# A change to a kernel

A Trainium2 kernel in Tile for eight cores. Each change is traced through the code before it is run; then its result is given, and at the end why.

## The reference

~~~python
import numpy as np
import jax
import jax.numpy as jnp
def _softmax(x, axis=-1):
    return jax.nn.softmax(x, axis=axis)
def _gelu(x):
    return jax.nn.gelu(x, approximate=True)
def _silu(x):
    return jax.nn.silu(x)
def _sigmoid(x):
    return jax.nn.sigmoid(x)
def _layernorm(x, axis=-1, eps=1e-05):
    m = jnp.mean(x, axis=axis, keepdims=True)
    v = jnp.var(x, axis=axis, keepdims=True)
    return (x - m) / jnp.sqrt(v + eps)
def _scatter_add(tgt, idx, src, axis=0):
    return tgt.at[idx].add(src)
def _segment_sum(src, seg, n):
    return jax.ops.segment_sum(src, seg, n)
kernel_name = 'mk_prb_d1_jaxref_r4_fc8c6e'
def setup_float32(seed: int=0):
    np.random.seed(seed)
    _w = jnp.asarray
    def _L0_attn_setup():
        import jax, jax.numpy as jnp
        import numpy as np
        H = 16
        D_IN = 512
        D_H = D_IN // H
        key = jax.random.key(0)
        k1, k2, k3 = jax.random.split(key, 3)
        b, L = (2, 512)
        x = jax.random.normal(k1, (b, L, D_IN), dtype=jnp.float32)
        W_qkv = jax.random.normal(k2, (3 * D_IN, D_IN), dtype=jnp.float32) * D_IN ** (-0.5)
        W_o = jax.random.normal(k3, (D_IN, D_IN), dtype=jnp.float32) * D_IN ** (-0.5)
        return {'x': x, 'W_qkv': W_qkv, 'W_o': W_o}
    _L0_attn_in = _L0_attn_setup()
    def _L0_ffn_setup():
        import jax, jax.numpy as jnp
        import numpy as np
        EPS = 1e-06
        Q_B = 128.0
        def layer_norm(x):
            mean = jnp.mean(x, axis=-1, keepdims=True)
            var = jnp.var(x, axis=-1, keepdims=True)
            return (x - mean) / jnp.sqrt(var + EPS)
        def absmax_quant(x):
            gamma = jnp.max(jnp.abs(x), axis=-1, keepdims=True)
            x_hat = jnp.clip(x * Q_B / gamma, -Q_B + EPS, Q_B - EPS)
            return x_hat * gamma / Q_B
        def ternarize_weights(w):
            gamma = jnp.mean(jnp.abs(w))
            return jnp.sign(jnp.round(w / (gamma + EPS))) * gamma
        def bitlinear(x, w):
            xn = layer_norm(x)
            x_hat = xn + jax.lax.stop_gradient(absmax_quant(xn) - xn)
            w_hat = w + jax.lax.stop_gradient(ternarize_weights(w) - w)
            return jnp.einsum('bsd,od->bso', x_hat, w_hat)
        key = jax.random.key(0)
        k1, k2, k3 = jax.random.split(key, 3)
        B, S, D = (4, 512, 512)
        x = jax.random.normal(k1, (B, S, D), dtype=jnp.float32)
        w_fc = jax.random.normal(k2, (4 * D, D), dtype=jnp.float32) / np.sqrt(D)
        w_proj = jax.random.normal(k3, (D, 4 * D), dtype=jnp.float32) / np.sqrt(4 * D)
        return {'x': x, 'w_fc': w_fc, 'w_proj': w_proj}
    _L0_ffn_in = _L0_ffn_setup()
    _d = {'L0_attn_x': _L0_attn_in['x'], 'L0_attn_W_qkv': _L0_attn_in['W_qkv'], 'L0_attn_W_o': _L0_attn_in['W_o'], 'L0_ffn_w_fc': _L0_ffn_in['w_fc'], 'L0_ffn_w_proj': _L0_ffn_in['w_proj']}
    _x0 = _d['L0_attn_x']
    _d['L0_attn_x'] = jax.random.normal(jax.random.fold_in(jax.random.key(0), 1), (8, 1024, 512), dtype=_x0.dtype)
    del _x0
    return _d
def reference_float32(L0_attn_x, L0_attn_W_qkv, L0_attn_W_o, L0_ffn_w_fc, L0_ffn_w_proj):
    def _L0_attn_ref(x, W_qkv, W_o):
        import jax, jax.numpy as jnp
        import numpy as np
        H = 16
        D_IN = 512
        D_H = D_IN // H
        b, L, _ = x.shape
        qkv = jnp.einsum('bld,ed->ble', x, W_qkv)
        qkv = qkv.reshape(b, 3, H, L, D_H)
        Q, K, V = (qkv[:, 0], qkv[:, 1], qkv[:, 2])
        scores = jnp.einsum('bhqd,bhkd->bhqk', Q, K) * D_H ** (-0.5)
        attn = jax.nn.softmax(scores, axis=-1)
        out = jnp.einsum('bhqk,bhkd->bhqd', attn, V)
        out = out.transpose(0, 2, 1, 3).reshape(b, L, D_IN)
        return jnp.einsum('bld,ed->ble', out, W_o)
    def _L0_ffn_ref(x, w_fc, w_proj):
        import jax, jax.numpy as jnp
        import numpy as np
        EPS = 1e-06
        Q_B = 128.0
        def layer_norm(x):
            mean = jnp.mean(x, axis=-1, keepdims=True)
            var = jnp.var(x, axis=-1, keepdims=True)
            return (x - mean) / jnp.sqrt(var + EPS)
        def absmax_quant(x):
            gamma = jnp.max(jnp.abs(x), axis=-1, keepdims=True)
            x_hat = jnp.clip(x * Q_B / gamma, -Q_B + EPS, Q_B - EPS)
            return x_hat * gamma / Q_B
        def ternarize_weights(w):
            gamma = jnp.mean(jnp.abs(w))
            return jnp.sign(jnp.round(w / (gamma + EPS))) * gamma
        def bitlinear(x, w):
            xn = layer_norm(x)
            x_hat = xn + jax.lax.stop_gradient(absmax_quant(xn) - xn)
            w_hat = w + jax.lax.stop_gradient(ternarize_weights(w) - w)
            return jnp.einsum('bsd,od->bso', x_hat, w_hat)
        h = bitlinear(x, w_fc)
        h = jax.nn.gelu(h, approximate=False)
        return bitlinear(h, w_proj)
    x = L0_attn_x
    xn = _layernorm(x, axis=-1)
    x = x + _L0_attn_ref(xn, L0_attn_W_qkv, L0_attn_W_o) + _L0_ffn_ref(xn, L0_ffn_w_fc, L0_ffn_w_proj)
    return x
_drawn_inputs = setup_float32
def setup_float32(seed=0):
    import zlib
    import numpy as np
    out = dict(_drawn_inputs(seed))
    spreads = {}
    factors = {}
    for name, (base, spread) in spreads.items():
        noise = np.random.default_rng([zlib.crc32(name.encode()), seed]).standard_normal(out[name].shape)
        drawn = base * np.exp(spread * noise) if base else spread * noise
        out[name] = jnp.asarray(drawn.astype(out[name].dtype))
    for name, factor in factors.items():
        out[name] = (out[name] * factor).astype(out[name].dtype)
    return out
def setup_inputs():
    return {k: jnp.asarray(v).astype(jnp.bfloat16) for k, v in setup_float32(0).items()}
def reference(**inputs):
    out = reference_float32(**{k: v.astype(jnp.float32) for k, v in inputs.items()})
    return jax.tree.map(lambda v: v.astype(jnp.bfloat16), out)
~~~

## The kernel

This version passes the check below.

~~~python
from concourse import bass, mybir
from concourse.masks import make_identity
F32, BF16 = mybir.dt.float32, mybir.dt.bfloat16
AF, ALU, AX = mybir.ActivationFunctionType, mybir.AluOpType, mybir.AxisListType
ET = mybir.EngineType
ALL8 = [list(range(8))]
CORES = ("core_a", "core_b", "hbm")
def input_shard_spec():
    return {
        "L0_attn_x": (CORES, None, None),
        "L0_ffn_w_fc": (CORES, None),
        "L0_ffn_w_proj": (None, CORES),
    }
def kernel(tc, ins, outs):
    nc = tc.nc
    x, wqkv, wo = ins["L0_attn_x"], ins["L0_attn_W_qkv"], ins["L0_attn_W_o"]
    wfc, wproj, out = ins["L0_ffn_w_fc"], ins["L0_ffn_w_proj"], outs[0]
    S32 = 32 ** -0.5
    with (
        tc.sbuf_pool(name="per", bufs=1) as per,
        tc.sbuf_pool(name="ov", bufs=1) as ov,
        tc.sbuf_pool(name="wk", bufs=2) as wk,
        tc.psum_pool(name="ps", bufs=3) as ps,
        tc.psum_pool(name="pm", bufs=1) as pm,
        tc.tile_pool(name="dr", bufs=1, space=bass.MemoryType.DRAM) as dr,
        tc.manual_schedule(engines={ET.PE, ET.Activation, ET.DVE, ET.Pool, ET.SP}),
    ):
        x_sb = per.tile([128, 2, 4, 512], BF16, name="x_sb")
        xnT = per.tile([128, 4, 1024], BF16, name="xnT")
        s2b = per.tile([128, 1024], F32, name="s2b")
        woT = per.tile([128, 4, 512], BF16, name="woT")
        wfcA = per.tile([128, 8, 1024], BF16, name="wfcA")
        wpA = per.tile([128, 8, 1024], BF16, name="wpA")
        KT = per.tile([128, 12 * 342], BF16, name="KT")
        V33 = per.tile([128, 32, 4, 33], BF16, name="V33")
        O = per.tile([128, 8, 512], BF16, name="O")
        ident = per.tile([128, 128], BF16, name="ident")
        ones_b = per.tile([128, 128], BF16, name="ones_b")
        ones_f = per.tile([128, 128], F32, name="ones_f")
        mv = per.tile([128, 8, 2], F32, name="mv")
        r1 = per.tile([128, 8], F32, name="r1")
        nmr1 = per.tile([128, 8], F32, name="nmr1")
        s2 = per.tile([128, 8], F32, name="s2")
        s2p = per.tile([128, 2, 8], BF16, name="s2p")
        tmp8 = per.tile([128, 8], F32, name="tmp8")
        part = per.tile([128, 2], F32, name="part")
        partA = per.tile([128, 8, 2], F32, name="partA")
        psm = per.tile([128, 2], F32, name="psm")
        ngam = per.tile([128, 2], F32, name="ngam")
        thr = per.tile([128, 2], F32, name="thr")
        nthr = per.tile([128, 2], F32, name="nthr")
        eps5 = per.tile([128, 1], F32, name="eps5")
        m2 = per.tile([128, 4, 2], F32, name="m2")
        bq = per.tile([128, 4], F32, name="bq")
        negC = per.tile([128, 4], F32, name="negC")
        blk = per.tile([128, 4], BF16, name="blk")
        eps6 = per.tile([128, 1], F32, name="eps6")
        Rb = per.tile([128, 512], F32, name="Rb")
        off = [0]
        def early(shape, name, at=None):
            n = 2
            for s in shape[1:]:
                n *= s
            if at is not None:
                return ov.tile(shape, BF16, name=name, offset=at)
            t = ov.tile(shape, BF16, name=name, offset=off[0])
            off[0] += (n + 31) // 32 * 32
            return t
        wraw = early([128, 12, 512], "wraw")
        wT = early([128, 4, 1536], "wT")
        QN = early([128, 12 * 342], "QN")
        woraw = early([128, 4, 512], "woraw")
        wfraw = early([128, 2, 512], "wfraw")
        wpraw = early([128, 4, 256], "wpraw")
        wfT = early([128, 4, 256], "wfT")
        wpT = early([128, 2, 512], "wpT")
        wfq = early([128, 1024], "wfq", 8192)
        wpq = early([128, 1024], "wpq", 10240)
        Vc = early([128, 32, 128], "Vc", 0)
        sqs = early([128, 2, 1024], "sq")
        dg = early([128, 8, 128], "dg")
        vsb2 = [early([114, 1536], f"vsb{i}") for i in range(2)]
        xr = x[0].rearrange("(jh p a) d -> jh p a d", jh=2, a=4)
        wr = wqkv.rearrange("(et p) d -> p et d", p=128)
        nc.sync.dma_start(out=x_sb[:, 0, 0:2], in_=xr[0, :, 0:2])
        nc.scalar.dma_start(out=x_sb[:, 0, 2:4], in_=xr[0, :, 2:4])
        nc.sync.dma_start(out=wraw[:, 0:4], in_=wr[:, 0:4])
        nc.scalar.dma_start(out=wraw[:, 4:8], in_=wr[:, 4:8])
        nc.sync.dma_start(out=wraw[:, 8:12], in_=wr[:, 8:12])
        nc.sync.dma_start(out=x_sb[:, 1], in_=xr[1])
        nc.sync.dma_start(out=wfraw[:], in_=wfc.rearrange("(k p) d -> p k d", p=128))
        nc.sync.dma_start(out=wpraw[:], in_=wproj.rearrange("(k p) f -> p k f", p=128))
        nc.sync.dma_start(out=woraw[:], in_=wo.rearrange("(k p) d -> p k d", p=128))
        nc.scalar.preload_act_table_set("natural_log_exp_and_others")
        make_identity(nc, ident[:])
        nc.vector.memset(ones_b[:], 1.0)
        nc.vector.memset(ones_f[:], 1.0)
        nc.vector.memset(eps5[:], 1e-5)
        nc.vector.memset(blk[:], 0.0)
        for b in range(4):
            nc.vector.memset(blk[32 * b : 32 * b + 32, b : b + 1], 1.0)
        nc.vector.memset(eps6[:], 1e-6)
        nc.vector.memset(V33[:, :, :, 32:33], 1.0)
        early_ps = [True]
        mi_n, hold = [0], [False]
        def mi(shape, dt, name):
            if early_ps[0]:
                return ps.tile(shape, dt, name=name, tag="s")
            mi_n[0] += 1
            tag = "mb" if hold[0] or mi_n[0] % 2 else "ma"
            return pm.tile(shape, dt, name=name, tag=tag, bufs=1)
        def mm(o, l, r, st, sp):
            nc.tensor.matmul(o, lhsT=l, rhs=r, start=st, stop=sp)
        def copy(eng, o, i):
            if eng is nc.scalar:
                nc.scalar.activation(o, i, AF.Copy)
            else:
                eng.tensor_copy(o, i)
        xn_tiles = {}
        def ln_half(jh):
            c = slice(4 * jh, 4 * jh + 4)
            for a in range(4):
                st = wk.tile([128, 6], F32, name="bst")
                nc.vector.bn_stats(st[:], x_sb[:, jh, a])
                nc.vector.bn_aggr(mv[:, 4 * jh + a], st[:])
            v = mv[:, c, 1]
            nc.scalar.activation(tmp8[:, c], v, AF.Ln, bias=eps5[:])
            nc.scalar.activation(r1[:, c], tmp8[:, c], AF.Exp, scale=-0.5)
            nc.vector.scalar_tensor_tensor(nmr1[:, c], mv[:, c, 0], -1.0, r1[:, c], ALU.mult, ALU.mult)
            for a in range(4):
                t = 4 * jh + a
                xn = wk.tile([128, 512], BF16, name="xn", bufs=4)
                nc.vector.tensor_scalar(xn[:], x_sb[:, jh, a], r1[:, t : t + 1], nmr1[:, t : t + 1], ALU.mult, ALU.add)
                xn_tiles[jh, a] = xn
        def ln2():
            nc.vector.tensor_tensor(s2[:], r1[:], r1[:], ALU.mult)
            nc.vector.tensor_tensor(s2[:], s2[:], mv[:, :, 1], ALU.mult)
            nc.scalar.activation(s2[:], s2[:], AF.Ln, bias=eps6[:])
            nc.scalar.activation(s2[:], s2[:], AF.Exp, scale=-0.5)
            nc.vector.tensor_copy(s2p[:, 0], s2[:])
            nc.vector.tensor_tensor(s2p[:, 1], s2[:], s2p[:, 0], ALU.subtract)
        def s2bc(jh):
            p = mi([128, 4, 128], F32, "pmb")
            for i in range(2):
                d = dg[:, 4 * i : 4 * i + 4]
                nc.vector.tensor_tensor(d, ident[:].unsqueeze(1).to_broadcast([128, 4, 128]),
                                        s2p[:, i, 4 * jh : 4 * jh + 4].unsqueeze(2).to_broadcast([128, 4, 128]), ALU.mult)
                mm(p[:], ones_b[:], d, i == 0, i == 1)
            nc.vector.tensor_copy(s2b[:].rearrange("q (jh p a) -> q jh a p", jh=2, a=4)[:, jh], p[:])
        def xT(jh, a0, dst, engs, pool=None):
            p = mi([128, 2, 4, 128], BF16, "pmt")
            for i in range(2):
                for dc in range(4):
                    nc.tensor.transpose(p[:, i, dc], xn_tiles[jh, a0 + i][:, dc * 128 : dc * 128 + 128], ident[:])
            d = dst[:].rearrange("q dc (jh p a) -> q jh a dc p", jh=2, a=4)
            for i in range(2):
                copy(engs[i], d[:, jh, a0 + i], p[:, i])
        def wtrans(et0, eng):
            p = mi([128, 2, 4, 128], BF16, "pmw")
            for i in range(2):
                for dc in range(4):
                    nc.tensor.transpose(p[:, i, dc], wraw[:, et0 + i, dc * 128 : dc * 128 + 128], ident[:])
            copy(eng, wT[:].rearrange("q dc (et e) -> q et dc e", e=128)[:, et0 : et0 + 2], p[:])
        bounds = [0, 86, 171, 257, 342]
        qk_eng = [0]
        def qkproj(ch, et0, engs):
            t0, t1 = bounds[ch], bounds[ch + 1]
            n = t1 - t0
            p = mi([128, 2, 2, 86], F32, "pmq")
            for qk in range(2):
                for e in range(2):
                    for dc in range(4):
                        b = 341 * qk
                        mm(p[:, qk, e, :n], wT[:, dc, (et0 + e) * 128 : (et0 + e) * 128 + 128],
                           xnT[:, dc, b + t0 : b + t1], dc == 0, dc == 3)
            for qk, dst in ((0, QN), (1, KT)):
                d = dst[:].rearrange("q (t e) -> q e t", e=12)[:, et0 : et0 + 2, t0:t1]
                copy(engs[qk], d, p[:, qk, :, :n])
        def norms(ch):
            sq = sqs
            q, k = QN[:, 1024 * ch : 1024 * ch + 1024], KT[:, 4 + 1024 * ch : 1028 + 1024 * ch]
            nc.vector.tensor_tensor(sq[:, 0], q, q, ALU.mult)
            nc.vector.tensor_tensor(sq[:, 1], k, k, ALU.mult)
            p = mi([128, 2, 8, 4], F32, "pmn")
            for i in range(2):
                for t in range(8):
                    mm(p[:, i, t], sq[:, i, 128 * t : 128 * t + 128], blk[:], True, True)
            nm = wk.tile([128, 2], F32, name="nm", bufs=1)
            nc.vector.tensor_reduce(nm[:], p[:].rearrange("p i t b -> p i (t b)"), AX.X, ALU.max)
            dq = wk.tile([128, 2, 128], BF16, name="dq", bufs=1)
            for i in range(2):
                nc.vector.tensor_scalar(dq[:, i], ident[:], nm[:, i : i + 1], None, ALU.mult)
            p = mi([128, 2, 128], F32, "pmd")
            mm(p[:], ones_b[:], dq[:], True, True)
            nc.vector.tensor_reduce(m2[:, ch], p[:], AX.X, ALU.max)
            e = bq[:, ch : ch + 1]
            nc.vector.tensor_scalar(e, m2[:, ch, 0:1], m2[:, ch, 1:2], 1e-30, ALU.mult, ALU.add)
            nc.scalar.activation(e, e, AF.Ln)
            nc.scalar.activation(e, e, AF.Exp, scale=0.5)
            nc.vector.tensor_scalar(e, e, -1.02 * S32, 70.0, ALU.mult, ALU.add)
            nc.vector.tensor_scalar(negC[:, ch : ch + 1], e, 0.0, None, ALU.min)
        qd = {}
        QR = {}
        def qstore(ch):
            t = dr.tile([128, 1024], BF16, name=f"qd{ch}")
            nc.sync.dma_start(out=t[:], in_=QN[:, 1024 * ch : 1024 * ch + 1024])
            qd[ch] = t
        def qload(ch, qc):
            t = per.tile([128, 2, 1024], BF16, name="QR", bufs=4)
            src = qd[ch][:].rearrange("(a d) j -> d a j", a=4)
            for rg in range(4):
                nc.sync.dma_start(out=t[32 * rg : 32 * rg + 32], in_=src[:, 2 * qc : 2 * qc + 2])
            QR[ch, qc] = t
        vd = dr.tile([342, 1536], BF16, name="vd")
        vsbs = {}
        def vproj(vt, ec):
            if ec == 0:
                vsbs[vt] = vsb2[vt % 2]
            p = mi([114, 512], F32, "pmv")
            tk = 682 + 114 * vt
            for dc in range(4):
                mm(p[:], xnT[:, dc, tk : tk + 114], wT[:, dc, ec * 512 : ec * 512 + 512], dc == 0, dc == 3)
            nc.vector.tensor_copy(vsbs[vt][:, ec * 512 : ec * 512 + 512], p[:])
            if ec == 2:
                nc.sync.dma_start(out=vd[114 * vt : 114 * vt + 114], in_=vsbs[vt][:])
                h0, h1 = ((0, 10), (10, 20), (20, 32))[vt]
                vf = vd[:].flatten()[1024 : 1024 + 16384 * 32].rearrange("(hh p e) -> p hh e", p=128, e=128)
                nc.sync.dma_start(out=Vc[:, h0:h1], in_=vf[:, h0:h1])
                nc.gpsimd.tensor_copy(V33[:, h0:h1, :, 0:32], Vc[:, h0:h1].rearrange("q h (b d) -> q h b d", b=4))
        Pt = {}
        def step(segs):
            P = per.tile([128, 4, 512], BF16, name="P", bufs=6)
            w = 512 // len(segs)
            h0 = segs[0][1]
            for pair in range(2):
                s = ps.tile([128, 2, 512], F32, name="s", tag="s")
                for n, (c, h, half) in enumerate(segs):
                    q = QR[h // 4, min(c, 1)]
                    jq = 256 * (h % 4) + (128 if c == 3 else 0)
                    j = 4 + 256 * h + 128 * half
                    for i in range(2):
                        b = 2 * pair + i
                        sl = slice(32 * b, 32 * b + 32)
                        rhs = q[sl, :, jq : jq + 256] if c == 0 else q[sl, (0, 0, 1, 1)[c], jq : jq + w]
                        mm(s[:, i, n * w : n * w + w], KT[sl, j : j + 128], rhs, True, True)
                nc.scalar.activation(P[:, 2 * pair : 2 * pair + 2], s[:], AF.Exp, scale=S32, bias=negC[:, h0 // 4 : h0 // 4 + 1])
            for n, (c, h, half) in enumerate(segs):
                Pt[c, h, half] = (P, n * w, w)
        tiles_of = {0: (0, 1, 2, 3), 1: (4, 5), 2: (6,), 3: (7,)}
        def pv(c, hs):
            ts = tiles_of[c]
            p = mi([128, 4, 33], F32, "pmo")
            n = 0
            for h in hs:
                for i in range(len(ts)):
                    for half in range(2):
                        P, o, w = Pt[c, h, half]
                        for b in range(4):
                            mm(p[:, n], P[:, b, o + 128 * i : o + 128 * i + 128], V33[:, 2 * h + half, b],
                               half == 0 and b == 0, half == 1 and b == 3)
                    n += 1
            rl = wk.tile([128, 4, 1], F32, name="rl")
            nc.vector.reciprocal(rl[:, :n], p[:, :n, 32:33])
            if len(hs) == 1:
                o, q, l = O[:, ts[0] : ts[0] + n, 32 * hs[0] : 32 * hs[0] + 32], p[:, :n, 0:32], rl[:, :n]
            else:
                o = O[:, ts[0], 32 * hs[0] : 32 * hs[0] + 32 * n].rearrange("q (h d) -> q h d", h=n)
                q, l = p[:, :n, 0:32], rl[:, :n]
            nc.vector.tensor_tensor(o, q, l.to_broadcast([128, n, 32]), ALU.mult)
        hT = None
        def ffn1(ft, t2):
            r, k = ft // 2, ft % 2
            p = mi([128, 512], F32, "pmf")
            for dc in range(4):
                mm(p[:], wfcA[:, r, dc * 256 + 128 * k : dc * 256 + 128 * k + 128], xnT[:, dc, 512 * t2 : 512 * t2 + 512], dc == 0, dc == 3)
            nc.vector.tensor_tensor(hT[:, ft, 512 * t2 : 512 * t2 + 512], p[:], s2b[:, 512 * t2 : 512 * t2 + 512], ALU.mult)
        AA, VV = (nc.scalar, nc.scalar), (nc.vector, nc.vector)
        ln_half(0)
        for i in range(4):
            wtrans(2 * i, nc.scalar)
        xT(0, 0, xnT, VV)
        xT(0, 2, xnT, VV)
        for i in range(4, 6):
            wtrans(2 * i, nc.scalar)
        for i in range(6):
            qkproj(0, 2 * i, AA)
        ln_half(1)
        qstore(0)
        qload(0, 0)
        xT(1, 0, xnT, AA)
        xT(1, 2, xnT, AA)
        nc.vector.tensor_reduce(part[:, 0:1], wfraw[:], AX.XY, ALU.add, apply_absolute_value=True)
        nc.vector.tensor_reduce(part[:, 1:2], wpraw[:], AX.XY, ALU.add, apply_absolute_value=True)
        def g_exchange():
            with tc.collective(replica_groups=ALL8, shared_outs=[partA[:]], sems=1) as cc:
                (rv,) = cc.sems
                inc = cc.remote_dma_broadcast_einops(partA[:], part[:], remote_sem=rv, repeat="R p f -> S p R f")
                cc.wait_inc(rv, inc, acquire=[partA[:]])
        g_exchange()
        norms(0)
        def fc_trans():
            p = mi([128, 4, 2, 128], BF16, "pmx")
            for k in range(2):
                for dc in range(4):
                    nc.tensor.transpose(p[:, dc, k], wfraw[:, k, dc * 128 : dc * 128 + 128], ident[:])
            nc.vector.tensor_copy(wfT[:].rearrange("q dc (k f) -> q dc k f", k=2), p[:])
            p = mi([128, 2, 4, 128], BF16, "pmy")
            for k in range(2):
                for oc in range(4):
                    nc.tensor.transpose(p[:, k, oc], wpraw[:, oc, k * 128 : k * 128 + 128], ident[:])
            nc.vector.tensor_copy(wpT[:].rearrange("q k (oc o) -> q k oc o", oc=4), p[:])
        for ec in range(3):
            vproj(0, ec)
        def gamma():
            nc.vector.tensor_reduce(psm[:], partA[:].rearrange("p r f -> p f r"), AX.X, ALU.add)
            p = mi([128, 2], F32, "pmg")
            mm(p[:], ones_f[:], psm[:], True, True)
            nc.vector.tensor_scalar(ngam[:], p[:], -(2.0 ** -20), None, ALU.mult)
            nc.vector.tensor_scalar(thr[:], ngam[:], -0.5, 0.5e-6, ALU.mult, ALU.add)
            nc.vector.tensor_scalar(nthr[:], thr[:], -1.0, None, ALU.mult)
            for i, (raw, q, dst) in enumerate(((wfT, wfq, wfcA), (wpT, wpq, wpA))):
                flat = raw[:].rearrange("q a b -> q (a b)")
                pos = wk.tile([128, 1024], BF16, name="pos", bufs=1)
                nc.vector.tensor_scalar(pos[:], flat, thr[:, i : i + 1], None, ALU.is_gt)
                nc.vector.scalar_tensor_tensor(q[:], flat, nthr[:, i : i + 1], pos[:], ALU.is_lt, ALU.subtract)
                with tc.collective(replica_groups=ALL8, shared_outs=[dst[:]], sems=1) as cc:
                    (rv,) = cc.sems
                    inc = cc.remote_dma_broadcast_einops(dst[:], q[:], remote_sem=rv, repeat="R p f -> S p R f")
                    cc.wait_inc(rv, inc, acquire=[dst[:]])
        def wo_trans():
            for k0 in range(0, 4, 2):
                p = mi([128, 2, 4, 128], BF16, "pmz")
                for i in range(2):
                    for dc in range(4):
                        nc.tensor.transpose(p[:, i, dc], woraw[:, k0 + i, dc * 128 : dc * 128 + 128], ident[:])
                nc.vector.tensor_copy(woT[:].rearrange("q dc (k e) -> q k dc e", k=4)[:, k0 : k0 + 2], p[:])
        early_ps[0] = False
        fills = []
        F = lambda c, f: fills.append((c, f))
        F(900, fc_trans)
        F(100, gamma)
        for ch in range(1, 4):
            for i in range(6):
                F(750, lambda ch=ch, i=i: qkproj(ch, 2 * i, (VV, VV)[i % 2]))
            F(500, lambda ch=ch: (norms(ch), qstore(ch), qload(ch, 0)))
            if ch < 3:
                for ec in range(3):
                    F(1050, lambda ch=ch, ec=ec: vproj(ch, ec))
        F(100, ln2)
        for jh in range(2):
            F(600, lambda jh=jh: s2bc(jh))
        def start_late():
            nonlocal hT
            hT = ov.tile([128, 16, 1024], BF16, name="hT", offset=0)
        F(0, start_late)
        for t2 in range(2):
            for ft in range(16):
                F(1050, lambda ft=ft, t2=t2: ffn1(ft, t2))
        done = [0.0]
        def run_fill(target):
            while fills and done[0] < target:
                c, f = fills.pop(0)
                done[0] += c
                f()
        stepsA = [[(0, h, half)] for h in range(16) for half in range(2)]
        stepsB = [[(1, h, 0), (1, h, 1)] for h in range(16)]
        for c in (2, 3):
            stepsB += [[(c, h + i, half) for i in range(2) for half in range(2)] for h in range(0, 16, 2)]
        pend = []
        def after(segs):
            hs = [h for c, h, half in segs if half == 1]
            if hs:
                pend.append((segs[0][0], hs))
        gel = [False]
        def gelu():
            gel[0] = True
            for jh in range(2):
                for g in range(4):
                    v = hT[:, 4 * g : 4 * g + 4, 512 * jh : 512 * jh + 512]
                    nc.scalar.activation(v, v, AF.Gelu, scale=ngam[:, 0:1])
            nc.scalar.preload_act_table_set("natural_log_exp_and_others")
        st_sb = per.tile([128, 8, 2], F32, name="st_sb")
        sc = per.tile([128, 8], F32, name="sc")
        nmu = per.tile([128, 8], F32, name="nmu")
        def late_tiles():
            nonlocal t2b, h2s, hs2, ob, evs
            t2b = ov.tile([128, 8, 512], BF16, name="t2b", offset=32768)
            hs2 = ov.tile([128, 8, 512], BF16, name="hs2", offset=40960)
            ob = [ov.tile([128, 512], BF16, name=f"ob{i}", offset=49152 + 1024 * i) for i in range(2)]
            h2s = ov.tile([128, 16, 512], BF16, name="h2", offset=51200)
        def ev_tiles():
            nonlocal evs
            evs = [ov.tile([128, 8, 512], BF16, name=f"ev{i}", offset=51200 + 8192 * i) for i in range(2)]
        t2b = h2s = hs2 = ob = evs = None
        def h_tok(ft, jh, a):
            return hT[:, ft, 512 * jh + a : 512 * jh + 512 : 4]
        def fold(jh, k):
            v = hT[:, :, 512 * jh : 512 * jh + 512]
            A = nc.vector.tensor_tensor
            if k < 4:
                A(h2s[:, 4 * k : 4 * k + 4], v[:, 4 * k : 4 * k + 4], v[:, 4 * k : 4 * k + 4], ALU.mult)
            elif k < 6:
                g = 4 * (k - 4)
                A(h2s[:, g : g + 4], h2s[:, g : g + 4], h2s[:, 8 + g : 12 + g], ALU.add)
                A(hs2[:, g : g + 4], v[:, g : g + 4], v[:, 8 + g : 12 + g], ALU.add)
            else:
                A(h2s[:, 0:4], h2s[:, 0:4], h2s[:, 4:8], ALU.add)
                A(hs2[:, 0:4], hs2[:, 0:4], hs2[:, 4:8], ALU.add)
        def stats(jh):
            p = mi([128, 4, 2], F32, "pms")
            for a in range(4):
                for i, src in enumerate((hs2, h2s)):
                    for g in range(4):
                        mm(p[:, a, i : i + 1], src[:, g, a:512:4], ones_b[:, 0:1], g == 0, g == 3)
            nc.vector.tensor_scalar(st_sb[:, 4 * jh : 4 * jh + 4], p[:], 1.0 / 2048, None, ALU.mult)
        def stats_fin2(jh):
            c = slice(4 * jh, 4 * jh + 4)
            mu, ms = st_sb[:, c, 0], st_sb[:, c, 1]
            t = tmp8[:, c]
            nc.vector.tensor_scalar(nmu[:, c], mu, -1.0, None, ALU.mult)
            nc.vector.tensor_tensor(t, mu, mu, ALU.mult)
            nc.vector.tensor_tensor(t, ms, t, ALU.subtract)
            nc.vector.tensor_scalar(t, t, 0.0, None, ALU.max)
            nc.scalar.activation(t, t, AF.Ln, bias=eps6[:])
            nc.scalar.activation(sc[:, c], t, AF.Exp, scale=-0.5)
            nc.vector.tensor_scalar(sc[:, c], sc[:, c], ngam[:, 1:2], None, ALU.mult)
        def rsum():
            rs = hs2[:, 0]
            with nc.allow_low_precision(reason="sums of 16 values in -1, 0, 1"):
                nc.vector.tensor_reduce(rs, wpA[:].rearrange("q r (k o) -> q o (r k)", k=2), AX.X, ALU.add)
            p = mi([128, 512], F32, "pmr")
            mm(p[:], ones_b[:], rs, True, True)
            nc.vector.tensor_copy(Rb[:], p[:])
        yp = {}
        ysb = {}
        def ffn2(t, part_):
            a, jh = t // 2, t % 2
            if part_ == 0:
                yp[t] = pm.tile([128, 512], F32, name="yp", tag="ma", bufs=1)
                hold[0] = True
            p = yp[t]
            for ft in range(4 * part_, 4 * part_ + 4):
                mm(p[:], h_tok(ft, jh, a), wpA[:, ft // 2, (ft % 2) * 512 : (ft % 2) * 512 + 512], ft == 0, ft == 15)
            if part_ == 3:
                hold[0] = False
                c = 4 * jh + a
                u = wk.tile([128, 512], F32, name="u", bufs=4)
                nc.vector.tensor_copy(u[:], p[:])
                yp[t] = u
        def comb(t):
            a, jh = t // 2, t % 2
            c, u = 4 * jh + a, yp[t]
            nc.vector.scalar_tensor_tensor(u[:], Rb[:], nmu[:, c : c + 1], u[:], ALU.mult, ALU.add)
            nc.vector.scalar_tensor_tensor(t2b[:, t], u[:], sc[:, c : c + 1], x_sb[:, jh, a], ALU.mult, ALU.add)
        oTs = {}
        def otrans(t, d0, d1):
            p = mi([128, 4, 128], BF16, "pmot")
            for dc in range(d0, d1):
                nc.tensor.transpose(p[:, dc], O[:, t, dc * 128 : dc * 128 + 128], ident[:])
            oT = wk.tile([128, 4, 128], BF16, name="oT", bufs=3)
            nc.vector.tensor_copy(oT[:, d0:d1], p[:, d0:d1])
            oTs[t] = oT
        def oproj(t, d0, d1):
            a, jh = t // 2, t % 2
            oT = oTs[t]
            q = mi([128, 512], F32, "pmop")
            for dc in range(d0, d1):
                mm(q[:], oT[:, dc], woT[:, dc], dc == d0, dc == d1 - 1)
            if d1 < 4:
                nc.vector.tensor_tensor(t2b[:, t], q[:], t2b[:, t], ALU.add)
                return
            ob_ = ob[t % 2]
            nc.vector.tensor_tensor(ob_[:], q[:], t2b[:, t], ALU.add)
            ev = evs[t % 2]
            with tc.collective(replica_groups=ALL8, shared_outs=[ev[:]], sems=1) as cc:
                (rv,) = cc.sems
                inc = cc.remote_dma_broadcast_einops(ev[:], ob_[:], remote_sem=rv, repeat="R p f -> S p R f")
                cc.wait_inc(rv, inc, acquire=[ev[:]])
            o = out.rearrange("r (jh p a) d -> a jh p r d", jh=2, a=4)
            nc.sync.dma_start(out=o[a, jh], in_=ev[:])
        def OP(t, d0=0, d1=4):
            F(100 * (d1 - d0), lambda: otrans(t, d0, d1))
            F(262 * (d1 - d0), lambda: oproj(t, d0, d1))
        F(0, gelu)
        F(900, wo_trans)
        F(0, late_tiles)
        F(300, rsum)
        k = 0
        for jh in range(2):
            for a in range(4):
                t = 2 * a + jh
                for pt in range(4):
                    F(1050, lambda t=t, pt=pt: ffn2(t, pt))
                    k = 4 * a + pt
                    if 2 <= k <= 8:
                        F(0, lambda jh=jh, k=k: fold(jh, k - 2))
                if a == 2:
                    F(900, lambda jh=jh: stats(jh))
                    F(0, lambda jh=jh: stats_fin2(jh))
                    for t in range(3):
                        F(0, lambda jh=jh, t=t: comb(2 * t + jh))
                if a == 3:
                    F(0, lambda jh=jh: comb(6 + jh))
        F(0, ev_tiles)
        for t in range(4):
            OP(t)
        GEL = 13000
        tot = sum(c for c, _ in fills)
        rate = (tot + 3000 - GEL) / 62
        done[0] = 0.0
        steps = stepsA + stepsB
        for i, segs in enumerate(steps):
            c, h = segs[0][:2]
            while (h // 4, min(c, 1)) not in QR:
                if c:
                    qload(h // 4, 1)
                else:
                    cc, f = fills.pop(0)
                    done[0] += cc
                    f()
            g0 = gel[0]
            step(segs)
            run_fill(rate * (i + 0.5) + GEL * g0)
            while pend:
                pv(*pend.pop(0))
            after(segs)
            run_fill(rate * (i + 1) + GEL * g0)
            if i == 32 + 17:
                for t in (4, 5):
                    OP(t)
            if i == 32 + 25:
                OP(6)
            if i == 32 + 30:
                OP(7, 0, 3)
        run_fill(1e18)
        while pend:
            pv(*pend.pop(0))
        OP(7, 3, 4)
        run_fill(1e18)
~~~

## The check

Each version is built for the chip and then run in the instruction-level simulator with its race detector on. The run must end, and the outputs must be finite and agree with the reference within bounds. A version can fail by a data race, a semaphore race, a deadlock, NaN or inf, wrong values, a read of memory that it has not written, or a refusal by the build. The simulator fills memory that was never written with NaN and refuses most reads of bytes that still belong to an earlier tile. Tile gives a tile its slot at its first write; tiles of one tag take their slots in the order in which the code first writes them, while other ready work may be reordered; a deadlock over slots is found when the kernel is built. The race detector takes semaphore waits and drains, with what follows from them, as order. Queue order serves between TensorE's matmuls and transposes, except in the row-tile case below; on another engine it does not order a compute instruction's write after an earlier compute instruction's read, whatever the distance. It also counts as data races, when nothing orders them, two engines on one PSUM bank and 32-partition quadrant, reads included; two matmuls from different row tiles of one tiling mode into one bank and quadrant; and two Pool instructions in which different Q7 cores both read or both write the same 16 partitions, the cores being counted from each operand's start partition. A wait on an engine's compute instruction covers its earlier compute instructions. Most reads of SBUF or PSUM bytes last written under another tensor's name are refused, padding included.

## Change 1, to the kernel above

~~~diff
--- before.py
+++ after.py
@@ -1,5 +1,8 @@
+from contextlib import ExitStack
 from concourse import bass, mybir
+from concourse.libnrt import get_dma_mask_from_physical
 from concourse.masks import make_identity
+from concourse.replica_groups import CoreAddress, logical_to_physical_core_id
 F32, BF16 = mybir.dt.float32, mybir.dt.bfloat16
 AF, ALU, AX = mybir.ActivationFunctionType, mybir.AluOpType, mybir.AxisListType
 ET = mybir.EngineType
@@ -11,12 +14,19 @@
         "L0_ffn_w_fc": (CORES, None),
         "L0_ffn_w_proj": (None, CORES),
     }
+def route(arm, src, dst):
+    base = arm.logical - arm.logical % 8
+    s = logical_to_physical_core_id(base + src, arm.node_id_4)
+    d = logical_to_physical_core_id(base + dst, arm.node_id_4)
+    a = CoreAddress.from_physical(d)
+    return a.pnc, a.rid, get_dma_mask_from_physical(s, d)
 def kernel(tc, ins, outs):
     nc = tc.nc
     x, wqkv, wo = ins["L0_attn_x"], ins["L0_attn_W_qkv"], ins["L0_attn_W_o"]
     wfc, wproj, out = ins["L0_ffn_w_fc"], ins["L0_ffn_w_proj"], outs[0]
     S32 = 32 ** -0.5
     with (
+        ExitStack() as stack,
         tc.sbuf_pool(name="per", bufs=1) as per,
         tc.sbuf_pool(name="ov", bufs=1) as ov,
         tc.sbuf_pool(name="wk", bufs=2) as wk,
@@ -117,7 +127,7 @@
             else:
                 eng.tensor_copy(o, i)
         xn_tiles = {}
-        def ln_half(jh):
+        def ln_half(jh, eng):
             c = slice(4 * jh, 4 * jh + 4)
             for a in range(4):
                 st = wk.tile([128, 6], F32, name="bst")
@@ -130,7 +140,7 @@
             for a in range(4):
                 t = 4 * jh + a
                 xn = wk.tile([128, 512], BF16, name="xn", bufs=4)
-                nc.vector.tensor_scalar(xn[:], x_sb[:, jh, a], r1[:, t : t + 1], nmr1[:, t : t + 1], ALU.mult, ALU.add)
+                eng.tensor_scalar(xn[:], x_sb[:, jh, a], r1[:, t : t + 1], nmr1[:, t : t + 1], ALU.mult, ALU.add)
                 xn_tiles[jh, a] = xn
         def ln2():
             nc.vector.tensor_tensor(s2[:], r1[:], r1[:], ALU.mult)
@@ -178,27 +188,33 @@
                 copy(engs[qk], d, p[:, qk, :, :n])
         def norms(ch):
             sq = sqs
-            q, k = QN[:, 1024 * ch : 1024 * ch + 1024], KT[:, 4 + 1024 * ch : 1028 + 1024 * ch]
-            nc.vector.tensor_tensor(sq[:, 0], q, q, ALU.mult)
-            nc.vector.tensor_tensor(sq[:, 1], k, k, ALU.mult)
-            p = mi([128, 2, 8, 4], F32, "pmn")
-            for i in range(2):
-                for t in range(8):
-                    mm(p[:, i, t], sq[:, i, 128 * t : 128 * t + 128], blk[:], True, True)
             nm = wk.tile([128, 2], F32, name="nm", bufs=1)
-            nc.vector.tensor_reduce(nm[:], p[:].rearrange("p i t b -> p i (t b)"), AX.X, ALU.max)
             dq = wk.tile([128, 2, 128], BF16, name="dq", bufs=1)
-            for i in range(2):
-                nc.vector.tensor_scalar(dq[:, i], ident[:], nm[:, i : i + 1], None, ALU.mult)
-            p = mi([128, 2, 128], F32, "pmd")
-            mm(p[:], ones_b[:], dq[:], True, True)
-            nc.vector.tensor_reduce(m2[:, ch], p[:], AX.X, ALU.max)
-            e = bq[:, ch : ch + 1]
-            nc.vector.tensor_scalar(e, m2[:, ch, 0:1], m2[:, ch, 1:2], 1e-30, ALU.mult, ALU.add)
-            nc.scalar.activation(e, e, AF.Ln)
-            nc.scalar.activation(e, e, AF.Exp, scale=0.5)
-            nc.vector.tensor_scalar(e, e, -1.02 * S32, 70.0, ALU.mult, ALU.add)
-            nc.vector.tensor_scalar(negC[:, ch : ch + 1], e, 0.0, None, ALU.min)
+            def n1():
+                q, k = QN[:, 1024 * ch : 1024 * ch + 1024], KT[:, 4 + 1024 * ch : 1028 + 1024 * ch]
+                nc.vector.tensor_tensor(sq[:, 0], q, q, ALU.mult)
+                nc.vector.tensor_tensor(sq[:, 1], k, k, ALU.mult)
+            def n2():
+                p = mi([128, 2, 8, 4], F32, "pmn")
+                for i in range(2):
+                    for t in range(8):
+                        mm(p[:, i, t], sq[:, i, 128 * t : 128 * t + 128], blk[:], True, True)
+                nc.vector.tensor_reduce(nm[:], p[:].rearrange("p i t b -> p i (t b)"), AX.X, ALU.max)
+                for i in range(2):
+                    nc.vector.tensor_scalar(dq[:, i], ident[:], nm[:, i : i + 1], None, ALU.mult)
+            def n3():
+                p = mi([128, 2, 128], F32, "pmd")
+                mm(p[:], ones_b[:], dq[:], True, True)
+                nc.vector.tensor_reduce(m2[:, ch], p[:], AX.X, ALU.max)
+                e = bq[:, ch : ch + 1]
+                nc.vector.tensor_scalar(e, m2[:, ch, 0:1], m2[:, ch, 1:2], 1e-30, ALU.mult, ALU.add)
+                nc.scalar.activation(e, e, AF.Ln)
+                nc.scalar.activation(e, e, AF.Exp, scale=0.5)
+                nc.vector.tensor_scalar(e, e, -1.02 * S32, 70.0, ALU.mult, ALU.add)
+                nc.vector.tensor_scalar(negC[:, ch : ch + 1], e, 0.0, None, ALU.min)
+                ready.add(ch)
+            return n1, n2, n3
+        ready = set()
         qd = {}
         QR = {}
         def qstore(ch):
@@ -275,7 +291,7 @@
                 mm(p[:], wfcA[:, r, dc * 256 + 128 * k : dc * 256 + 128 * k + 128], xnT[:, dc, 512 * t2 : 512 * t2 + 512], dc == 0, dc == 3)
             nc.vector.tensor_tensor(hT[:, ft, 512 * t2 : 512 * t2 + 512], p[:], s2b[:, 512 * t2 : 512 * t2 + 512], ALU.mult)
         AA, VV = (nc.scalar, nc.scalar), (nc.vector, nc.vector)
-        ln_half(0)
+        ln_half(0, nc.vector)
         for i in range(4):
             wtrans(2 * i, nc.scalar)
         xT(0, 0, xnT, VV)
@@ -284,11 +300,15 @@
             wtrans(2 * i, nc.scalar)
         for i in range(6):
             qkproj(0, 2 * i, AA)
-        ln_half(1)
         qstore(0)
         qload(0, 0)
+        n1, n2, n3 = norms(0)
+        n1()
+        ln_half(1, nc.gpsimd)
+        n2()
         xT(1, 0, xnT, AA)
         xT(1, 2, xnT, AA)
+        n3()
         nc.vector.tensor_reduce(part[:, 0:1], wfraw[:], AX.XY, ALU.add, apply_absolute_value=True)
         nc.vector.tensor_reduce(part[:, 1:2], wpraw[:], AX.XY, ALU.add, apply_absolute_value=True)
         def g_exchange():
@@ -297,7 +317,6 @@
                 inc = cc.remote_dma_broadcast_einops(partA[:], part[:], remote_sem=rv, repeat="R p f -> S p R f")
                 cc.wait_inc(rv, inc, acquire=[partA[:]])
         g_exchange()
-        norms(0)
         def fc_trans():
             p = mi([128, 4, 2, 128], BF16, "pmx")
             for k in range(2):
@@ -309,8 +328,6 @@
                 for oc in range(4):
                     nc.tensor.transpose(p[:, k, oc], wpraw[:, oc, k * 128 : k * 128 + 128], ident[:])
             nc.vector.tensor_copy(wpT[:].rearrange("q k (oc o) -> q k oc o", oc=4), p[:])
-        for ec in range(3):
-            vproj(0, ec)
         def gamma():
             nc.vector.tensor_reduce(psm[:], partA[:].rearrange("p r f -> p f r"), AX.X, ALU.add)
             p = mi([128, 2], F32, "pmg")
@@ -318,15 +335,16 @@
             nc.vector.tensor_scalar(ngam[:], p[:], -(2.0 ** -20), None, ALU.mult)
             nc.vector.tensor_scalar(thr[:], ngam[:], -0.5, 0.5e-6, ALU.mult, ALU.add)
             nc.vector.tensor_scalar(nthr[:], thr[:], -1.0, None, ALU.mult)
-            for i, (raw, q, dst) in enumerate(((wfT, wfq, wfcA), (wpT, wpq, wpA))):
-                flat = raw[:].rearrange("q a b -> q (a b)")
-                pos = wk.tile([128, 1024], BF16, name="pos", bufs=1)
-                nc.vector.tensor_scalar(pos[:], flat, thr[:, i : i + 1], None, ALU.is_gt)
-                nc.vector.scalar_tensor_tensor(q[:], flat, nthr[:, i : i + 1], pos[:], ALU.is_lt, ALU.subtract)
-                with tc.collective(replica_groups=ALL8, shared_outs=[dst[:]], sems=1) as cc:
-                    (rv,) = cc.sems
-                    inc = cc.remote_dma_broadcast_einops(dst[:], q[:], remote_sem=rv, repeat="R p f -> S p R f")
-                    cc.wait_inc(rv, inc, acquire=[dst[:]])
+        def ternary(i):
+            raw, q, dst = ((wfT, wfq, wfcA), (wpT, wpq, wpA))[i]
+            flat = raw[:].rearrange("q a b -> q (a b)")
+            pos = wk.tile([128, 1024], BF16, name="pos", bufs=1)
+            nc.vector.tensor_scalar(pos[:], flat, thr[:, i : i + 1], None, ALU.is_gt)
+            nc.vector.scalar_tensor_tensor(q[:], flat, nthr[:, i : i + 1], pos[:], ALU.is_lt, ALU.subtract)
+            with tc.collective(replica_groups=ALL8, shared_outs=[dst[:]], sems=1) as cc:
+                (rv,) = cc.sems
+                inc = cc.remote_dma_broadcast_einops(dst[:], q[:], remote_sem=rv, repeat="R p f -> S p R f")
+                cc.wait_inc(rv, inc, acquire=[dst[:]])
         def wo_trans():
             for k0 in range(0, 4, 2):
                 p = mi([128, 2, 4, 128], BF16, "pmz")
@@ -337,22 +355,39 @@
         early_ps[0] = False
         fills = []
         F = lambda c, f: fills.append((c, f))
+        for ec in range(3):
+            F(1050, lambda ec=ec: vproj(0, ec))
         F(900, fc_trans)
+        F(750, lambda: qkproj(1, 0, VV))
+        F(750, lambda: qkproj(1, 2, VV))
         F(100, gamma)
+        F(750, lambda: qkproj(1, 4, VV))
+        F(0, lambda: ternary(0))
+        F(750, lambda: qkproj(1, 6, VV))
+        F(750, lambda: qkproj(1, 8, VV))
+        F(750, lambda: qkproj(1, 10, VV))
         for ch in range(1, 4):
-            for i in range(6):
-                F(750, lambda ch=ch, i=i: qkproj(ch, 2 * i, (VV, VV)[i % 2]))
-            F(500, lambda ch=ch: (norms(ch), qstore(ch), qload(ch, 0)))
-            if ch < 3:
-                for ec in range(3):
-                    F(1050, lambda ch=ch, ec=ec: vproj(ch, ec))
-        F(100, ln2)
-        for jh in range(2):
-            F(600, lambda jh=jh: s2bc(jh))
+            if ch > 1:
+                for i in range(6):
+                    F(750, lambda ch=ch, i=i: qkproj(ch, 2 * i, VV))
+            n1, n2, n3 = norms(ch)
+            F(0, lambda ch=ch, n1=n1: (qstore(ch), qload(ch, 0), n1()))
+            rest = [(1050, lambda ch=ch, ec=ec: vproj(ch, ec)) for ec in range(3)] if ch < 3 else \
+                [(100, ln2), (600, lambda: s2bc(0)), (600, lambda: s2bc(1))]
+            F(*rest[0])
+            if ch == 1:
+                F(0, lambda: ternary(1))
+            F(400, n2)
+            F(*rest[1])
+            F(100, n3)
+            F(*rest[2])
+        F(900, wo_trans)
         def start_late():
             nonlocal hT
             hT = ov.tile([128, 16, 1024], BF16, name="hT", offset=0)
         F(0, start_late)
+        F(0, lambda: late_tiles())
+        F(0, lambda: rsum1())
         for t2 in range(2):
             for ft in range(16):
                 F(1050, lambda ft=ft, t2=t2: ffn1(ft, t2))
@@ -383,26 +418,23 @@
         sc = per.tile([128, 8], F32, name="sc")
         nmu = per.tile([128, 8], F32, name="nmu")
         def late_tiles():
-            nonlocal t2b, h2s, hs2, ob, evs
+            nonlocal t2b, h2s, hs2, ob
             t2b = ov.tile([128, 8, 512], BF16, name="t2b", offset=32768)
             hs2 = ov.tile([128, 8, 512], BF16, name="hs2", offset=40960)
             ob = [ov.tile([128, 512], BF16, name=f"ob{i}", offset=49152 + 1024 * i) for i in range(2)]
             h2s = ov.tile([128, 16, 512], BF16, name="h2", offset=51200)
-        def ev_tiles():
-            nonlocal evs
-            evs = [ov.tile([128, 8, 512], BF16, name=f"ev{i}", offset=51200 + 8192 * i) for i in range(2)]
-        t2b = h2s = hs2 = ob = evs = None
+        t2b = h2s = hs2 = ob = None
         def h_tok(ft, jh, a):
             return hT[:, ft, 512 * jh + a : 512 * jh + 512 : 4]
         def fold(jh, k):
             v = hT[:, :, 512 * jh : 512 * jh + 512]
             A = nc.vector.tensor_tensor
-            if k < 4:
-                A(h2s[:, 4 * k : 4 * k + 4], v[:, 4 * k : 4 * k + 4], v[:, 4 * k : 4 * k + 4], ALU.mult)
-            elif k < 6:
-                g = 4 * (k - 4)
-                A(h2s[:, g : g + 4], h2s[:, g : g + 4], h2s[:, 8 + g : 12 + g], ALU.add)
-                A(hs2[:, g : g + 4], v[:, g : g + 4], v[:, 8 + g : 12 + g], ALU.add)
+            if k < 8:
+                A(h2s[:, 2 * k : 2 * k + 2], v[:, 2 * k : 2 * k + 2], v[:, 2 * k : 2 * k + 2], ALU.mult)
+            elif k < 12:
+                g = 2 * (k - 8)
+                A(h2s[:, g : g + 2], h2s[:, g : g + 2], h2s[:, 8 + g : 10 + g], ALU.add)
+                A(hs2[:, g : g + 2], v[:, g : g + 2], v[:, 8 + g : 10 + g], ALU.add)
             else:
                 A(h2s[:, 0:4], h2s[:, 0:4], h2s[:, 4:8], ALU.add)
                 A(hs2[:, 0:4], hs2[:, 0:4], hs2[:, 4:8], ALU.add)
@@ -424,12 +456,15 @@
             nc.scalar.activation(t, t, AF.Ln, bias=eps6[:])
             nc.scalar.activation(sc[:, c], t, AF.Exp, scale=-0.5)
             nc.vector.tensor_scalar(sc[:, c], sc[:, c], ngam[:, 1:2], None, ALU.mult)
-        def rsum():
-            rs = hs2[:, 0]
-            with nc.allow_low_precision(reason="sums of 16 values in -1, 0, 1"):
-                nc.vector.tensor_reduce(rs, wpA[:].rearrange("q r (k o) -> q o (r k)", k=2), AX.X, ALU.add)
+        def rsum1():
+            v = wpA[:].rearrange("q r (k o) -> q (r k) o", k=2)
+            w = hs2[:]
+            nc.gpsimd.tensor_tensor(w, v[:, 0:8], v[:, 8:16], ALU.add)
+            for n in (4, 2, 1):
+                nc.gpsimd.tensor_tensor(w[:, 0:n], w[:, 0:n], w[:, n : 2 * n], ALU.add)
+        def rsum2():
             p = mi([128, 512], F32, "pmr")
-            mm(p[:], ones_b[:], rs, True, True)
+            mm(p[:], ones_b[:], hs2[:, 0], True, True)
             nc.vector.tensor_copy(Rb[:], p[:])
         yp = {}
         ysb = {}
@@ -471,39 +506,58 @@
                 return
             ob_ = ob[t % 2]
             nc.vector.tensor_tensor(ob_[:], q[:], t2b[:, t], ALU.add)
-            ev = evs[t % 2]
-            with tc.collective(replica_groups=ALL8, shared_outs=[ev[:]], sems=1) as cc:
-                (rv,) = cc.sems
-                inc = cc.remote_dma_broadcast_einops(ev[:], ob_[:], remote_sem=rv, repeat="R p f -> S p R f")
-                cc.wait_inc(rv, inc, acquire=[ev[:]])
-            o = out.rearrange("r (jh p a) d -> a jh p r d", jh=2, a=4)
-            nc.sync.dma_start(out=o[a, jh], in_=ev[:])
+            rv = col.sems[t]
+            for arm in tc.SwitchCoreId([ET.Pool, ET.SP], n=128):
+                me = arm.logical % 8
+                pnc, rid, mask = route(arm, me, 0)
+                col.remote_dma(gd[t, me], ob_[:], remote_sem=rv, pid=pnc, routing_id=rid, dma_engine_mask=mask)
+                if me == 0:
+                    n = sum(bin(route(arm, q, 0)[2]).count("1") for q in range(8))
+                    col.wait_inc(rv, n, acquire=[gd[t]])
+                    nc.sync.dma_start(out=o_t[a, jh], in_=gd[t])
+        gd = nc.dram_tensor("gath", [8, 8, 128, 512], BF16)
+        o_t = out.rearrange("r (jh p a) d -> a jh r p d", jh=2, a=4)
+        col = None
+        def open_gather():
+            nonlocal col
+            col = stack.enter_context(tc.collective(replica_groups=ALL8, shared_outs=[gd[:]], sems=8))
         def OP(t, d0=0, d1=4):
             F(100 * (d1 - d0), lambda: otrans(t, d0, d1))
             F(262 * (d1 - d0), lambda: oproj(t, d0, d1))
         F(0, gelu)
-        F(900, wo_trans)
-        F(0, late_tiles)
-        F(300, rsum)
-        k = 0
-        for jh in range(2):
-            for a in range(4):
-                t = 2 * a + jh
-                for pt in range(4):
-                    F(1050, lambda t=t, pt=pt: ffn2(t, pt))
-                    k = 4 * a + pt
-                    if 2 <= k <= 8:
-                        F(0, lambda jh=jh, k=k: fold(jh, k - 2))
-                if a == 2:
-                    F(900, lambda jh=jh: stats(jh))
-                    F(0, lambda jh=jh: stats_fin2(jh))
-                    for t in range(3):
-                        F(0, lambda jh=jh, t=t: comb(2 * t + jh))
-                if a == 3:
-                    F(0, lambda jh=jh: comb(6 + jh))
-        F(0, ev_tiles)
-        for t in range(4):
-            OP(t)
+        F(300, rsum2)
+        F(0, gelu)
+        done_c, stats_done = set(), set()
+        order = [(0, 0), (1, 0), (0, 1), (1, 1), (2, 0), (2, 1), (3, 0), (3, 1)]
+        folds = [(jh, k) for jh in range(2) for k in range(13)]
+        for a, jh in order:
+            t = 2 * a + jh
+            for pt in range(4):
+                F(1050, lambda t=t, pt=pt: ffn2(t, pt))
+                if (a, jh) != (0, 0):
+                    for _ in range(3):
+                        if folds:
+                            F(0, lambda f=folds.pop(0): fold(*f))
+                            if not folds or folds[0][1] == 0:
+                                j = 1 if not folds else 0
+                                F(300, lambda j=j: (stats(j), stats_fin2(j)))
+                                for b in range(2):
+                                    late = (b, j)
+                                    if order.index(late) <= order.index((a, jh)) and not (late == (a, jh) and pt < 3):
+                                        F(0, lambda l=late: comb(2 * l[0] + l[1]))
+                                        done_c.add(late)
+                                stats_done.add(j)
+            for l in order[: order.index((a, jh)) + 1]:
+                if l not in done_c and l[1] in stats_done:
+                    F(0, lambda l=l: comb(2 * l[0] + l[1]))
+                    done_c.add(l)
+            if (a, jh) == (2, 0):
+                F(0, open_gather)
+                OP(0)
+                OP(1)
+            if (a, jh) == (2, 1):
+                OP(2)
+                OP(3)
         GEL = 13000
         tot = sum(c for c, _ in fills)
         rate = (tot + 3000 - GEL) / 62
@@ -511,7 +565,7 @@
         steps = stepsA + stepsB
         for i, segs in enumerate(steps):
             c, h = segs[0][:2]
-            while (h // 4, min(c, 1)) not in QR:
+            while (h // 4, min(c, 1)) not in QR or h // 4 not in ready:
                 if c:
                     qload(h // 4, 1)
                 else:
@@ -521,7 +575,7 @@
             g0 = gel[0]
             step(segs)
             run_fill(rate * (i + 0.5) + GEL * g0)
-            while pend:
+            while pend and i >= 5:
                 pv(*pend.pop(0))
             after(segs)
             run_fill(rate * (i + 1) + GEL * g0)
@@ -537,3 +591,4 @@
             pv(*pend.pop(0))
         OP(7, 3, 4)
         run_fill(1e18)
+        stack.close()
~~~

### Trace

1. Hunks in order.
   - Imports, `route`, `stack`: core addresses and DMA masks; an exit stack.
   - `ln_half(jh, eng)`: half 1's `xn` scale moves to Pool.
   - `norms` becomes n1/n2/n3, sharing `nm`, `dq` and `sqs`; adds the set `ready`.
   - The prologue is reordered, and `vproj(0, ec)` moves into the fills.
   - `gamma` is split, leaving `ternary(i)`.
   - The fills are reordered; `wo_trans`, `late_tiles` and a new `rsum1` come before `ffn1`.
   - `ev_tiles` goes; `fold` becomes 13 pieces.
   - `rsum` becomes `rsum1` (Pool, on `hs2`) and `rsum2` (PE, DVE).
   - The final exchange becomes a `remote_dma` into DRAM `gd`, 8 semaphores, output stored by core 0.
   - The tail order changes: `F(0, gelu)`, `F(300, rsum2)`, `F(0, gelu)`, then a new ffn2/fold/comb order.
   - The step loop waits on `ready`, and `pv` waits for `i >= 5`.

2. Pool `tensor_scalar`. Are the operands legal there? `x_sb`, `r1`, `nmr1` and `xn` are all SBUF, and the Trainium skill bars Pool from PSUM only. The four half-1 `xn` tiles take the slots of half 0, whose readers in `xT(0, 0)` and `xT(0, 2)` are written earlier. No cycle there.

3. Split norms. For ch 1 to 3, `wk.tile` for `nm` and `dq` with `bufs=1` is called while the fills are being listed. Could three pending tiles block one another? Slots are given at the first write, in n2. The list runs n1(1), n2(1), n3(1), n1(2), and so on, so each ch's last reader in n3 precedes the next ch's writer. `sqs` is handled the same way: n2(ch) reads before n1(ch+1) writes.

4. Delayed `pv` with `P` at `bufs=6`. Do seven P tiles have to live at once? Steps 0 to 5 fill six slots. At i=5, after `step(segs)`, `pend` holds h=0 and h=1, and `pv` reads steps 0 to 3. Step 6 then takes slot 0, whose reader is already issued. Six suffice.

5. V33 before `pv`. The fills now open with three `vproj(0, ec)`, 3150 cost units. The total is about 101500, so `rate` is about (101500+3000-13000)/62 = 1476. Before the `pv` at i=5 the target is about 8100, so `V33[:, 0:10]` is written in program order. The second part ends near 12300 and is first needed for h=5 at i=12, target about 18400. The third ends near 20450 and is needed at i=22, target about 33200. Each is written before its read.

6. `ready`. Step 8 is the first with h//4 = 1. If n3(1) has not run, the `c == 0` arm pops fills until it has. For c above 0 all four ch are ready. The loop ends.

7. Overlay bytes. `hs2` covers 40960 to 49152, over the tail of `wpraw`, `wfT`, `wpT` and most of `sqs`. `t2b` covers 32768 to 40960, over `woraw`. Is any old tile read after the new one's first write? `wo_trans` now comes before `start_late`. n3(3) and s2bc(1) come before `late_tiles`, and `ternary(1)` is earlier still. `rsum1` writes `hs2` after the last old reader in the list.

8. `rsum1` on Pool. `v[:, 0:8] + v[:, 8:16]` is [128, 8, 512], matching `hs2`; the loop folds n = 4, 2, 1 into `w[:, 0]`. The sums are integers of magnitude at most 16, exact in BF16. Every operand starts at partition 0, so each Q7 core keeps its own 16 partitions. `rsum2` reads `hs2[:, 0]` before fold k=8 overwrites it.

9. Folds. Three pieces per part start at (1, 0): 12 there, and the 13th at (0, 1) part 0, then `stats(0)` and the combs of (0, 0) and (1, 0), both already converted to `u`. Half 1's 13th piece falls at (1, 1) part 0; comb of (0, 1) follows, and comb of (1, 1) is held until its part 3. At most two `u` are live against `bufs=4`. OP(0) to OP(3) follow their combs.

10. Gather. `gd[t, me]` is [128, 512], and `gd[t]` is [8, 128, 512] against `o_t[a, jh]` in order r, p, d. `ob[t % 2]` is rewritten two tiles later; whether its local read is tracked lies inside `remote_dma`, which is not printed. The count `n` sums mask bits over eight senders; what each sender adds to `rv` is not printed either. Whether the check reads only core 0's output is also not shown.

11. The tail list holds `F(0, gelu)` twice. Does `gelu` work on a different half each time? Its body is unchanged: `for jh in range(2): for g in range(4)` runs all eight slices, `v = hT[...]`, `nc.scalar.activation(v, v, AF.Gelu, scale=ngam[:, 0:1])`. It has no argument and no guard; `gel[0]` only shifts fill targets. So each element of `hT` is transformed twice.

12. Is the second pass harmless? In the fill list only `rsum2` stands between the two passes, touching `hs2`, `wpA` and `Rb`. The first pass gives g = Gelu(ngam0 · h), as intended, since `wfcA` holds negated ternary signs. The second gives Gelu(ngam0 · g). `ngam` is minus the mean absolute weight, about -0.035 for normals over sqrt(512). For small arguments Gelu(z) is close to z/2, so the result is near -0.018 g.

13. Does normalisation hide it? The layer norm after it removes the scale but not the sign. With g's variance of about 0.3, the new variance is about 1e-4, above the 1e-6 epsilon. The normalised `h` is therefore roughly negated, and so is the whole FFN term: `sc` and `wpA` are unchanged and do not compensate. That term has magnitude about 0.0176 · sqrt(1100), near 0.6, so the error is about 1.2 against an output of order 1. All values stay finite.

14. Ordering of the two passes: both are ScalarE in-place operations on one tile that Tile tracks, so this causes no race, only a deterministic double application.

15. Weighing. The certain fault is the second `F(0, gelu)`, met on every schedule. The gather carries possible faults in unprinted builder code, a race or a semaphore error among them, but no printed line shows one. The forecast is finite output far from the reference.

Verdict before the run: it gives wrong values (chance of passing: 3 in 100).

### Result

The version gave wrong values.

~~~text
AssertionError: relative error 1.074511e+00 > 2e-2
assert 1.074510589240243 < 0.02
~~~

## Trying a fix

Step 11 found it: `F(0, gelu)` is listed twice, so `gelu` overwrites `hT` twice. The relative error 1.074511e+00 against 2e-2 fits the negated FFN term of steps 12 and 13. The repair must leave one pass; keeping the first preserves its place before `rsum2`.

~~~diff
--- before.py
+++ after.py
@@ -527,5 +527,4 @@
         F(0, gelu)
         F(300, rsum2)
-        F(0, gelu)
         done_c, stats_done = set(), set()
         order = [(0, 0), (1, 0), (0, 1), (1, 1), (2, 0), (2, 1), (3, 0), (3, 1)]
~~~

`hT` then goes through Gelu once before `ffn2` and the folds read it. The removed entry costs 0 and `gel[0]` is already true there, so `rate` and the fill targets stay. No tile or semaphore is added. The remaining risk is a second numerical slip in the 13 folds, the comb order or the gather, hidden under the large error; the printed slices and order show none. Chance of passing: 94 in 100.

The patched version passed the check.

The pass confirms one application of Gelu to `hT`, and that no second fault in the folds, combs or gather shows in the check; the patched version was not run on a chip. The patch cures the fault by deleting one call. It adds no order and gives up nothing the change set out to do. The code lists `gelu` nowhere else. No run tested the moved `wo_trans`, the Pool scale or the DRAM gather alone, so each is unproven alone.

## Why change 1 failed

A pass that overwrites its own input, and whose result changes when it is applied to its own output, must run once. Gelu is such a function, and nothing in `gelu` stops a second run. The rule comes from the code. Before the change the tail list held a single `F(0, gelu)`, and that single entry was the only protection.

By the Trainium skill's page on ScalarE an ACTIVATE computes `func(scale * in + bias)`, so a chip would give the doubly transformed values too (not run).

The trace in hindsight. Step 11 decided it, by reading that `gelu` has no argument or guard; steps 12 and 13 carried it to a sign-reversed FFN term.

One detail of step 12 is false: `rsum2` touches `hs2`, `ones_b` and `Rb`, but not `wpA`, which `rsum1` reads earlier. It leaves `hT` alone, so that step's conclusion stands. In step 7 the list for `t2b` is short: its bytes also cover the end of `QN`, all of `wfraw` and most of `wpraw`, whose accesses are queued earlier too.

The 1476 rate, the 12 folds in (1, 0) and the six P slots recount correctly. Step 13 is wrong to call `sc` unchanged: `stats_fin2` computes it from the statistics of `hT`, so its value grows as the variance shrinks. Only its sign stays, and so the negation is not undone. The 1100 there is low as well: the threshold of half the mean absolute weight keeps about 69 percent of 2048 normal weights, near 1400, which puts the FFN term near 0.66. The variances near 0.3 and 1e-4 and the error near 1.2 were rough estimates that no run measured.

Step 10 left the tracking of `ob` and the amounts added to `rv` to unprinted lines. The patched version keeps the gather unchanged and passes, so neither made the check fail. Its pass also bears out steps 3, 4 and 7 on slots and overlays.

To carry over. When a change reorders a list of queued closures, count how often each one is queued, and for any that updates a buffer in place check that a second run is either impossible or harmless.
